# A change to a kernel

A Trainium2 kernel in raw Bass. Each change is traced through the code before it is run; then its result is given, and at the end why.

## The inputs

The reference program's inputs, by name, type and shape:

~~~text
L0_attn_x: float32 [8, 1024, 512]
L0_attn_Wq: float32 [512, 512]
L0_attn_Wk: float32 [512, 512]
L0_attn_Wv: float32 [512, 512]
L0_attn_Wo: float32 [512, 512]
L0_attn_bo: float32 [512]
L0_attn_wk_comp: float32 [16]
L0_attn_wv_comp: float32 [16]
L0_attn_pe: float32 [16, 512]
L0_attn_Wg: float32 [512, 3]
L0_attn_bg: float32 [3]
L0_ffn_base_W: float32 [512, 512]
L0_ffn_base_b: float32 [512]
L0_ffn_shared_A: float32 [16, 512]
L0_ffn_shared_B: float32 [512, 16]
L0_ffn_routed_A: float32 [6, 16, 512]
L0_ffn_routed_B: float32 [6, 512, 16]
L0_ffn_router_W: float32 [6, 512]
L0_ffn_router_b: float32 [6]
L0_c: float32 [8, 512]
L0_wmod: float32 [512, 3072]
~~~

## The kernel

This version passes the check below. Parts that the changes do not touch are left out, as marked.

~~~python
from contextlib import ExitStack
import numpy as np
import concourse.bass as bass
from concourse import mybir
F32 = mybir.dt.float32
F32R = mybir.dt.float32r
BF16 = mybir.dt.bfloat16
U32 = mybir.dt.uint32
ALU = mybir.AluOpType
ACT = mybir.ActivationFunctionType
AX = mybir.AxisListType
P = 128
B, S, D = 8, 1024, 512
NT = S // P
NC = D // P
H, HD = 16, 32
CB, NB = 16, 64
SB, TOPK = 8, 2
NSEL = SB * TOPK
CS = NSEL + NB
E, R = 6, 16
NZ = R + E * R
# ... lines 23 to 26 left out
C_ID, C_ROT, C_BLK, C_TOK, C_IO, C_WM, C_CM, C_END = np.cumsum(
    [0, P, NT * 2 * HD, 2 * (NB - 8) + 8, NT * NSEL, 8, 3 * P, NT * NB]).tolist()
def constants():
# ... lines 30 to 37 left out
    half = HD // 2
# ... lines 39 to 43 left out
    out[:, C_BLK:C_TOK] = np.arange(2 * (NB - 8) + 8)[None] - (NB - 8) == p[:, None] // CB
    out[:, C_TOK:C_IO] = (tok - np.arange(NSEL) % SB).reshape(P, -1)
    out[:, C_IO:C_WM] = np.arange(8)
    return out
N_FIRST = 2
# ... lines 49 to 58 stand in the diff
R_STEPS = 13
QUADS = 3 * NT
FIRST_ORDER = [("Q", 0), ("K", 1), ("QT", 0), ("G", 1), ("Y", 0), ("KT", 0),
               ("H2T", 0), ("Z", 1), ("F", 0), ("ZT", 1), ("V", 1), ("HT", 0)]
SLOT_ORDER = [("Y", 1), ("Q", 0), ("K", 1), ("QT", 0), ("G", 0), ("H2T", 0),
# ... lines 64 to 79 left out
SEGMENTS = {"pro": SETUP_UNITS + HEAD_UNITS + TURN_UNITS,
            "loop": units_of([FIRST_ORDER] + [SLOT_ORDER] * (NT - 2) + [TURN_ORDER]),
            "epi": units_of([END_FIRST_ORDER] + [END_SLOT_ORDER] * (NT - 2) + [LAST_ORDER])}
def m_unit(seg, b, name, t):
    i, bank = next((i, u[2]) for i, u in enumerate(SEGMENTS[seg]) if u[:2] == (name, t))
    before = sum(u[2] == bank for u in SEGMENTS[seg][:i])
    per = {s: sum(u[2] == bank for u in units) for s, units in SEGMENTS.items()}
# ... lines 87 to 92 left out
def group(g):
    return divmod(g, 2)
def head_column(half, j, i):
# ... lines 96 to 101 stand in the diff
    with ExitStack() as ctx:
        def sb(name, shape, dt=F32):
            return ctx.enter_context(nc.sbuf_tensor(name, shape, dt))
# ... lines 105 to 107 left out
        def sem(name):
            return ctx.enter_context(nc.semaphore(name))
        w_hi = sb("w_hi", [P, 3, NC, D], F32R)
        w_lo = sb("w_lo", [P, 3, NC, D], F32R)
        wo_s, wo_lo = sb_shared("wo_s", "wo_lo", [P, NC, D])
        wo_hi = sb("wo_hi", [P, NC, D], F32R)
        wbt_s, wbt_lo = sb_shared("wbt_s", "wbt_lo", [P, NC, D])
        wbt_hi = sb("wbt_hi", [P, NC, D], F32R)
        wa_s = sb("wa_s", [P, NC, NZ + E])
        wb_s = sb("wb_s", [NZ + 1, D])
        wg_s = sb("wg_s", [P, NC, 3])
        cst = sb("cst", [P, C_WM])
        ident = cst[:, C_ID:C_ROT]
# ... lines 121 to 128 left out
        csmask = sb("csmask", [P, NT, CS])
        wcol = sb("wcol", [P, 1])
        blkw = sb("blkw", [P, C_TOK - C_BLK])
        wrow = sb("wrow", [P, CB])
        peT = sb("peT", [P, NC, CB])
# ... lines 134 to 140 stand in the diff
        cT_s = sb("cT_s", [P, NC, B])
        silu = sb("silu", [P, 3, NC, B])
# ... lines 143 to 145 left out
        gbc = sb("gbc", [P, 3, D])
# ... lines 147 to 159 left out
        v_s = sb("v_s", [P, NT, D])
# ... lines 161 to 163 left out
        csv = sb("csv", [P, D])
        csk = sb("csk", [P, NC, CS])
        qs = sb("qs", [P, NC])
        imp = sb("imp", [1, NB])
        top = sb("top", [1, 8])
        topi = sb("topi", [1, 8], U32)
# ... lines 170 to 180 stand in the diff
        wmax = sb("wmax", [P, H])
        wden = sb("wden", [P, 3, H])
        pT = sb("pT", [P, 3, 2, 4, P])
        pT_prev, pT_own, pT_cs = pT[:, 0], pT[:, 1], pT[:, 2]
        aT, aT_lo = sb_shared("aT", "aT_lo", [P, NC, P])
        aT_hi = sb("aT_hi", [P, NC, P], F32R)
        xc = sb("xc", [P, 2, D])
        x1 = sb("x1", [P, D])
# ... lines 189 to 210 left out
        ps_s = ctx.enter_context(nc.psum_tensor("ps_s", [P, 4, 512], F32))
# ... lines 212 to 214 left out
        ps_t = ctx.enter_context(nc.psum_tensor("ps_t", [P, 4, P], F32))
        ps_o = ctx.enter_context(nc.psum_tensor("ps_o", [P, NC, P], F32))
        spare_t = ps_s[:, 0, :].rearrange("p (k n) -> p k n", k=4)
        ps_cv, ps_c = ps_s[:, 1, :], ps_s[:, 2, :]
        d_first, d_rest = sem("d_first"), sem("d_rest")
        d_w = sem("d_w")
        d_wo, d_wf = sem("d_wo"), sem("d_wf")
        d_mod = [sem("d_mod0"), sem("d_mod1")]
# ... lines 223 to 229 stand in the diff
        set_v, set_a, set_g = sem("set_v"), sem("set_a"), sem("set_g")
        m_full = [sem(f"m_full{i}") for i in range(5)]
# ... lines 232 to 235 left out
        tw_full, tc_full = sem("tw_full"), sem("tc_full")
        tw_done, tc_done = sem("tw_done"), sem("tc_done")
        pvw_done, pvc_done = sem("pvw_done"), sem("pvc_done")
        wr_ok = sem("wr_ok")
        cv_full, cv_done = sem("cv_full"), sem("cv_done")
# ... lines 241 to 243 left out
        cs_ok = sem("cs_ok")
        cs_exp = sem("cs_exp")
# ... lines 246 to 252 left out
        c_full, c_done = sem("c_full"), sem("c_done")
# ... lines 254 to 261 stand in the diff
        h2hi_ok, h2lo_ok = sem("h2hi_ok"), sem("h2lo_ok")
        r_ok, r_exp = sem("r_ok"), sem("r_exp")
        modc_ok, moda_ok = sem("modc_ok"), sem("moda_ok")
        whi_ok, wlo_ok = sem("whi_ok"), sem("wlo_ok")
        hhi_ok, hlo_ok = sem("hhi_ok"), sem("hlo_ok")
# ... lines 267 to 274 stand in the diff
            return ps_m[bank], m_done[bank]
# ... lines 276 to 278 left out
        def m_full_at(seg, b, name, t):
            bank, before = m_unit(seg, b, name, t)
            return m_full[bank], before + 2
        def m_done_at(seg, b, name, t):
            bank, before = m_unit(seg, b, name, t)
            return m_done[bank], before + 2
        def parts(t):
            return (0, NSEL), (NSEL, NSEL + blocks_seen(t))
        block = ctx.enter_context(nc.Block())
        @block.sync
        def _(sp):
# ... lines 290 to 303 left out
            def load_xa(T_former, b, t):
                if T_former is not None:
                    sp.wait_ge(rope_ok, 2 * T_former + 2)
                sp.dma_start(xa[:, t % 2, :], x[b, t * P:(t + 1) * P, :]).then_inc(d_xa[t % 2], 16)
            def load_xc(T, b, t):
                if T > 1:
# ... lines 310 to 319 stand in the diff
                sp.dma_start(wbt_s[:], wbt.rearrange("(c p) n -> p c n", p=P)).then_inc(d_wf, 16)
                sp.dma_start(wb_s[0:NZ, :], wb[0:NZ, :]).then_inc(d_wf, 16)
                sp.dma_start(wb_s[NZ:NZ + 1, :], wb[NZ:NZ + 1, :]).then_inc(d_wf, 16)
            load_xa(None, 0, 0)
            for i in range(3):
                sp.dma_start(w_stage[i], wqkv[:, i * D:(i + 1) * D].rearrange("(c p) n -> p c n", p=P)).then_inc(d_wqkv[i], 16)
# ... lines 326 to 342 left out
            def batch(b, a):
# ... lines 344 to 348 left out
                if a:
# ... lines 350 to 359 stand in the diff
            for b in range(B - 1):
                batch(b, True)
            batch(B - 1, False)
            sp.wait_ge(d_out, 16 * (B * NT + 1))
            sp.wait_ge(d_scr, 48)
        @block.tensor
        def _(pe_):
# ... lines 367 to 371 left out
            def mod_rows(i, chunks=range(NC)):
# ... lines 373 to 377 left out
                for c in chunks:
                    mm = pe_.matmul(ps[0:B, :], silu[:, 2, c, :], wm_ring[n % 2][:, c, :], start=(c == 0), stop=(c == NC - 1))
                if chunks[-1] == NC - 1:
                    mm.then_inc(full, 1)
            def mod_columns(name, i):
# ... lines 383 to 386 left out
                for k in range(2):
                    for c in range(NC):
                        n = (k * NC + c) * B
                        mm = pe_.transpose(ps[:, n:n + B], modr[:, k, c * P:(c + 1) * P], ident[0:B, 0:B])
# ... lines 391 to 408 left out
            def project(seg, b, t, name, col, chunks=range(NC)):
# ... lines 410 to 419 left out
                for c in chunks:
                    pe_.matmul(ps[:], h_hi[:, c, :], w_hi[:, col, c, :], start=(c == 0), stop=False)
                    pe_.matmul(ps[:], h_hi[:, c, :], w_lo[:, col, c, :], start=False, stop=False)
                    mm = pe_.matmul(ps[:], h_lo[:, c, :], w_hi[:, col, c, :], start=False, stop=(c == NC - 1))
                if c == NC - 1:
                    mm.then_inc(full, 1)
            def transpose_rot(seg, b, t, T, name, src, n):
# ... lines 427 to 429 left out
                for c in range(NC):
                    mm = pe_.transpose(ps[:, c * P:(c + 1) * P], src[:, c * P:(c + 1) * P], ident)
                mm.then_inc(full, 1)
            def gate_logits(seg, b, t, chunks=range(NC)):
# ... lines 434 to 438 left out
                for c in chunks:
                    mm = pe_.matmul(ps[:, 0:3], hT[:, c, :], wg_s[:, c, :], start=(c == 0), stop=(c == NC - 1))
# ... lines 441 to 462 stand in the diff
                pe_.wait_ge(b_ok, B_STEPS * ba + 3)
                for c in range(NC):
                    mm = pe_.matmul(ps_c[0:1, 0:NB], qs[:, c:c + 1], csk[:, c, NSEL:CS], start=(c == 0), stop=(c == NC - 1))
                mm.then_inc(c_full, 1)
            def spread_positions(ba):
                pe_.wait_ge(c_done, C_UNITS * ba + 2)
# ... lines 469 to 479 stand in the diff
                    pe_.wait_ge(tc_done, 4 * (NT * b + t) + 1)
            def cs_scores(b, t):
# ... lines 482 to 488 stand in the diff
                    for j in range(4):
                        rows = slice(HD * j, HD * j + HD)
                        mm = pe_.matmul(ps_s[:, j, c * CS:c * CS + n], qT[rows, c, t * P:(t + 1) * P], csk[rows, c, 0:n],
                                        start=True, stop=True, skip_group_check=True)
                mm.then_inc(s_full, 1)
            def window_scores(b, t, half):
                quad_free(b, t, half)
                k0, n = ((t - 1) * P, 2 * P) if t else (0, P)
                for i in range(2):
                    for j in range(4):
                        rows = slice(HD * j, HD * j + HD)
                        c = 2 * half + i
                        mm = pe_.matmul(ps_s[:, j, (i + 1) * 2 * P - n:(i + 1) * 2 * P], qT[rows, c, t * P:(t + 1) * P],
                                        kT[rows, c, k0:k0 + n], start=True, stop=True, skip_group_check=True)
                mm.then_inc(s_full, 1)
            def transpose_window(b, t, g):
                n = 4 * (NT * b + t) + g
                half, i = group(g)
# ... lines 507 to 510 left out
                for j in range(4):
                    mm = pe_.transpose(ps_t[:, j, :], pw[:, head_column(half, j, i), :], ident)
                mm.then_inc(tw_full, 1)
            def transpose_cs(b, t, g):
# ... lines 515 to 521 left out
                if former:
# ... lines 523 to 531 stand in the diff
                    cols = slice(P * c + HD * j, P * c + HD * j + HD)
                    mm = pe_.matmul(ps_o[HD * j:HD * j + HD, c, :], src[0:rows, cols], probs[0:rows, j, :], start=start, stop=stop,
                                    skip_group_check=True)
                return mm
            def window_values(b, t, g):
# ... lines 537 to 542 left out
                if t:
                    pe_.wait_ge(tw_done, 2 * n + 2)
                    add_values(g, v_s[:, t - 1, :], pT_prev[:, g % 2], True, False)
                pe_.wait_ge(tw_done, 2 * n + 3)
                add_values(g, v_s[:, t, :], pT_own[:, g % 2], False, False).then_inc(pvw_done, 1)
# ... lines 548 to 561 stand in the diff
            def output_low(seg, b, t, chunks=range(NC)):
                ps, full = m_target(seg, b, "Y", t)
                if chunks[0] == 0:
                    pe_.wait_ge(alo_ok, NT * b + t + 2)
                for c in chunks:
                    mm = pe_.matmul(ps[:], aT_lo[:, c, :], wo_hi[:, c, :], start=False, stop=(c == NC - 1))
                if c == NC - 1:
                    mm.then_inc(full, 1)
            def transpose_h2(seg, b, t):
# ... lines 571 to 573 left out
                for c in range(NC):
                    mm = pe_.transpose(ps[:, c * P:(c + 1) * P], xc[:, t % 2, c * P:(c + 1) * P], ident)
                mm.then_inc(full, 1)
            def lora_down(seg, b, t):
# ... lines 578 to 580 left out
                for c in range(NC):
                    mm = pe_.matmul(ps[:, 0:NZ + E], h2T[:, c, :], wa_s[:, c, :], start=(c == 0), stop=(c == NC - 1))
                mm.then_inc(full, 1)
            def transpose_z(seg, b, t):
                pe_.wait_ge(*m_free_at(seg, b, "ZT", t))
                ps, full = m_target(seg, b, "ZT", t)
                pe_.wait_ge(r_ok, R_STEPS * (NT * b + t + 1) + 1)
                pe_.transpose(ps[0:NZ + 1, 0:P], zr[:, :], ident).then_inc(full, 1)
            def feed(seg, b, t, chunks=range(NC)):
                ps, _ = m_target(seg, b, "F", t)
                if chunks[0] == 0:
# ... lines 592 to 599 stand in the diff
                ps, _ = m_target(seg, b, "F", t)
                if chunks[0] == 0:
                    pe_.wait_ge(h2lo_ok, NT * b + t + 2)
                for c in chunks:
                    pe_.matmul(ps[:], h2_lo[:, c, :], wbt_hi[:, c, :], start=False, stop=False)
# ... lines 605 to 612 stand in the diff
                Ta = NT * ba + t
# ... lines 614 to 705 left out
            def turn(seg, b):
# ... lines 707 to 730 left out
                transpose_window(ba, 0, 1)
# ... lines 732 to 738 stand in the diff
                    transpose_h2(seg, b, t)
# ... lines 740 to 746 left out
                spread_positions(ba)
# ... lines 748 to 754 stand in the diff
                    feed(seg, b, t, [1])
# ... lines 756 to 875 left out
        def _(act):
# ... lines 877 to 910 left out
            def h_scaled(seg, b, t, name, dst, mod, mod_sem, mod_count):
                act.wait_ge(*m_full_at(seg, b, name, t))
                ps, done = m_bank(seg, b, name, t)
# ... lines 914 to 925 left out
            def copy_v(seg, b, t):
                act.wait_ge(*m_full_at(seg, b, "V", t))
                ps, done = m_bank(seg, b, "V", t)
                act.activation(v_s[:, t, :], ps[:], ACT.Copy).then_inc(done, 1)
            def copy_qT(seg, b, t):
                act.wait_ge(*m_full_at(seg, b, "QT", t))
                ps, done = m_bank(seg, b, "QT", t)
                act.activation(qT[:, :, t * P:(t + 1) * P], ps[:].rearrange("p (c n) -> p c n", c=NC), ACT.Copy,
                               scale=float(SCALE)).then_inc(done, 1)
            def copy_kT(seg, b, t):
                act.wait_ge(*m_full_at(seg, b, "KT", t))
                ps, done = m_bank(seg, b, "KT", t)
                act.activation(kT[:, :, t * P:(t + 1) * P], ps[:].rearrange("p (c n) -> p c n", c=NC), ACT.Copy
                               ).then_inc(done, 1)
            def gate_exp(Ta):
                act.wait_ge(g_ok, G_STEPS * Ta + 2)
                act.activation(gl[:, 3:6], gl[:, 0:3], ACT.Exp, bias=gl[:, 6:7], accum_out=gl[:, 7:8]).then_inc(g_exp, 1)
# ... lines 943 to 952 stand in the diff
                    act.wait_ge(tw_full, 4 * T + 1)
                for j in range(4):
                    if j % 2 == 0:
                        act.wait_ge(wmax_ok, 4 * T + 2 * half + j // 2 + 2)
# ... lines 957 to 968 left out
            def copy_z(seg, b, t):
                act.wait_ge(*m_full_at(seg, b, "Z", t))
                ps, done = m_bank(seg, b, "Z", t)
                act.wait_ge(r_ok, R_STEPS * (NT * b + t) + 1)
                act.activation(zs[:, :], ps[:, 0:NZ + E], ACT.Copy).then_inc(done, 1)
            def router_exp(b, t):
                T = NT * b + t
                act.wait_ge(r_ok, R_STEPS * T + 3)
                act.activation(ro[:, 8:14], ro[:, 0:6], ACT.Exp, bias=ro[:, 6:7], accum_out=ro[:, 7:8]).then_inc(r_exp, 1)
            def copy_zT(seg, b, t):
                act.wait_ge(*m_full_at(seg, b, "ZT", t))
                ps, done = m_bank(seg, b, "ZT", t)
                act.activation(zT[:, :], ps[0:NZ + 1, 0:P], ACT.Copy).then_inc(done, 1)
            def probs_copy(b, t, g):
                n = 4 * (NT * b + t) + g
# ... lines 984 to 990 stand in the diff
                act.activation(aT_hi[:], ps_o[:], ACT.Copy).then_inc(ahi_ok, 1)
                act.activation(aT[:], ps_o[:], ACT.Copy).then_inc(o_done, 1)
# ... lines 993 to 1014 stand in the diff
                Ta = NT * ba + t
# ... lines 1016 to 1021 left out
                probs_copy(b, 0, 3)
# ... lines 1023 to 1029 stand in the diff
                probs_copy(b, 1, 0)
                probs_copy(b, 1, 1)
                copy_kT(seg, b, t)
                probs_copy(b, 1, 2)
                h_scaled(seg, b, t, "H2T", h2T, mod_c, modc_ok, b + 1)
# ... lines 1035 to 1069 left out
            def turn(seg, b):
# ... lines 1071 to 1079 left out
                if c2:
                    h_scaled(seg, b, t, "H2T", h2T, mod_c, modc_ok, b + 1)
                    split_h2(seg, b, t)
                copy_v(seg, b, t)
                if c2:
# ... lines 1085 to 1097 stand in the diff
                seg, b, Ta = "pro", 0, t
                mod_part(t)
                h_scaled(seg, b, t + 1, "HT", hT, mod_a, moda_ok, 1)
                gate_exp(t)
                split_h(seg, b, t + 1, t + 1, t)
# ... lines 1103 to 1108 stand in the diff
                probs_copy(b, 0, 0)
                window_exp(b, 1, 0)
                probs_copy(b, 0, 1)
                probs_copy(b, 0, 2)
                window_norm(b, 1, 0)
# ... lines 1114 to 1120 stand in the diff
                probs_copy(b, 1, 1)
                h_scaled(seg, b, t, "H2T", h2T, mod_c, modc_ok, b + 1)
# ... lines 1123 to 1168 left out
            for b in range(B - 1):
# ... lines 1170 to 1172 left out
                turn("loop", b)
            end_first("epi", B - 1)
            for s in range(2, NT):
                end_slot("epi", B - 1, s)
            last("epi", B - 1)
# ... lines 1178 to 1185 stand in the diff
            gp.wait_ge(set_g, SETUP_G + 1)
            def deviation_a(Ta):
# ... lines 1188 to 1195 left out
            def cs_subtract(b, t):
                T = NT * b + t
                gp.wait_ge(cs_ok, CS_STEPS * T + 4)
                for w, (lo, hi) in enumerate(parts(t)):
                    v = css[:, :, lo:hi]
                    gp.tensor_tensor(v, v, cm[:, w, :].unsqueeze(2).broadcast_to([P, H, hi - lo]), ALU.subtract
                                     ).then_inc(cs_shift, 1)
# ... lines 1203 to 1230 stand in the diff
            def lower_h2(b, t):
                gp.wait_ge(h2hi_ok, NT * b + t + 2)
                gp.tensor_tensor(h2_lo[:], h2T[:], h2_hi[:], ALU.subtract).then_inc(h2lo_ok, 1)
            def split_h(Ta):
                gp.wait_ge(hhi_ok, Ta + 2)
                gp.tensor_tensor(h_lo[:], hT[:], h_hi[:], ALU.subtract).then_inc(hlo_ok, 1)
# ... lines 1237 to 1243 stand in the diff
                gp.tensor_tensor(ra[:].rearrange("p (c m k) -> p c m k", c=NC, k=CB),
                                 kT[:, :, t * P:(t + 1) * P].rearrange("p c (m k) -> p c m k", k=CB),
                                 wrow[:].unsqueeze(1).unsqueeze(1).broadcast_to([P, NC, P // CB, CB]), ALU.mult
                                 ).then_inc(ckp_ok, 1)
            def first_slot(seg, b):
                t, ba = 0, b + 1
                Ta = NT * ba + t
# ... lines 1251 to 1261 stand in the diff
                lower_h2(b, t)
# ... lines 1263 to 1278 left out
            def turn(seg, b):
# ... lines 1280 to 1289 left out
                if c2:
# ... lines 1291 to 1299 stand in the diff
                rotate(seg, b, t, t, "K", kr)
                split_h(t + 1)
# ... lines 1302 to 1315 stand in the diff
            def end_slot(seg, b, s):
# ... lines 1317 to 1347 left out
        def _(dve):
            steps = [0]
            def setup(ins):
                steps[0] += 1
                ins.then_inc(set_v, 1)
                dve.wait_ge(set_v, steps[0] + 1)
# ... lines 1354 to 1362 left out
            def tables():
                setup(dve.tensor_copy(ident_b[:], ident))
                setup(dve.tensor_copy(later[:], masks[:, 0:P]))
                setup(dve.tensor_copy(keep_own[:], masks[:, P:2 * P]))
                setup(dve.tensor_copy(keep_prev[:], masks[:, 2 * P:3 * P]))
                setup(dve.memset(low[:], NEG))
                setup(dve.tensor_copy(csmask[:, :, NSEL:CS], masks[:, 3 * P:].rearrange("p (t n) -> p t n", t=NT)))
# ... lines 1370 to 1375 stand in the diff
                dve.wait_ge(*m_full_at("pro", 0, f"MOD{i}", 0))
                ps, done = m_bank("pro", 0, f"MOD{i}", 0)
                dve.tensor_copy(gpart[0], ps[0:B, :]).then_inc(done, 1)
                dve.wait_ge(*m_done_at("pro", 0, f"MOD{i}", 0))
                setup(dve.tensor_scalar(gpart[1], gpart[0], 0.0, 2.0, ALU.is_ge, ALU.mult))
# ... lines 1381 to 1411 left out
                dve.wait_ge(d_xa[tile_a % 2], 16 * (4 * (b + 1 if seg == "loop" else b) + tile_a // 2 + 1))
# ... lines 1413 to 1419 left out
            def rope(seg, b, t, name):
# ... lines 1421 to 1432 left out
                for e in range(2):
                    half = HD // 2
                    w = rot[:, t, HD + e * half:HD + (e + 1) * half].unsqueeze(1).broadcast_to([P, H, half])
                    ins = dve.tensor_tensor(r4[:, :, :, e], q4[:, :, :, 1 - e], w, ALU.mult)
# ... lines 1437 to 1474 left out
            def split_probs(b, t, g):
# ... lines 1476 to 1483 left out
                dve.copy_predicated(pT_own[:, g % 2], keep_own[:].unsqueeze(1).broadcast_to([P, 4, P]), ps_t[:]
                                    ).then_inc(tw_done, 1 if t else 2)
            def cs_mask(b, t):
# ... lines 1487 to 1493 stand in the diff
                                            ps_s[:, 2 * p:2 * p + 2, 0:4 * CS].rearrange("p j (c n) -> p j c n", c=4)[:, :, :, 0:n],
                                            mask, ALU.add)
                ins.then_inc(s_done, 1)
            def cs_max(b, t):
# ... lines 1498 to 1500 left out
                for w, (lo, hi) in enumerate(parts(t)):
                    dve.tensor_reduce(cm[:, w, :], css[:, :, lo:hi], AX.X, ALU.max).then_inc(cs_ok, 1)
                dve.wait_ge(cs_ok, base + 3)
                dve.tensor_scalar(cm[:], cm[:], FLOOR, None, ALU.max).then_inc(cs_ok, 1)
# ... lines 1505 to 1513 stand in the diff
                dve.reciprocal(cden[:, 2:4, :], cden[:, 0:2, :]).then_inc(cs_ok, 1)
                dve.wait_ge(cs_ok, base + 8)
                for w, g in ((2, 1), (3, 0)):
                    dve.tensor_scalar(cden[:, w, :], cden[:, w, :], gates[:, t, g:g + 1], None, ALU.mult).then_inc(cs_ok, 1)
            def residual(seg, b, t):
# ... lines 1519 to 1529 stand in the diff
                base = R_STEPS * T
# ... lines 1531 to 1533 left out
                if part == 0:
                    dve.wait_ge(*m_done_at(seg, b, "Z", t))
                    dve.tensor_tensor(logit, zs[:, NZ:NZ + E], rb_s[:], ALU.add).then_inc(r_ok, 1)
# ... lines 1537 to 1559 left out
                dve.scalar_tensor_tensor(out=chosen, in0=chosen, scalar=norm, in1=e, op0=ALU.mult, op1=ALU.mult
                                         ).then_inc(r_ok, 1)
                dve.wait_ge(r_ok, base + 13)
                dve.tensor_tensor(zr[:, R:NZ].rearrange("p (e r) -> p e r", e=E),
                                  zs[:, R:NZ].rearrange("p (e r) -> p e r", e=E),
                                  chosen.unsqueeze(2).broadcast_to([P, E, R]), ALU.mult).then_inc(r_ok, 1)
            def final(seg, b, t):
# ... lines 1567 to 1574 stand in the diff
            def sum_keys(Ta, t):
                dve.wait_ge(ckp_ok, Ta + 2)
                nb = P // CB
                dve.tensor_reduce(ckn[:, :, nb * t:nb * t + nb], ra[:].rearrange("p (c m k) -> p c m k", c=NC, k=CB),
                                  AX.X, ALU.add).then_inc(ckr_ok, 1)
# ... lines 1580 to 1789 left out
def kernel(L0_attn_x, L0_attn_Wq, L0_attn_Wk, L0_attn_Wv, L0_attn_Wo, L0_attn_bo, L0_attn_wk_comp, L0_attn_wv_comp,
# ... lines 1791 to 1816 left out
    ins = {k: nc.dram_tensor(f"{k}_in", a.shape, mybir.dt.from_np(a.dtype), kind="ExternalInput").ap()
           for k, a in arrays.items()}
    gscr = nc.dram_tensor("gate_rows", [3, B, D], F32, kind="Internal").ap()
# ... lines 1820 to 1823 left out
~~~

## The check

Each version is built for the chip and then run in the instruction-level simulator with its race detector on. The run must end, and the outputs must be finite and agree with the reference within bounds. A version can fail by a data race, a semaphore race, a deadlock, NaN or inf, wrong values, a read of memory that it has not written, or a refusal by the build. The simulator fills memory that was never written with NaN and refuses most reads of bytes that still belong to an earlier tile.

## Change 1, to the kernel above

~~~diff
--- before.py
+++ after.py
@@ -49,10 +49,10 @@
 N_REST = 1 + P // CB + 7
 MODS = (0, 1, 2, 5, 3, 4)
 SILU_STEPS = 3
-C_UNITS = 3
-GUARD_STEPS = 3 + 6 + 5 + 8 + 1
+C_UNITS = 2
+GUARD_STEPS = 3 + 6 + 6 + 8 + 1
 SETUP_V = GUARD_STEPS + 2
-SETUP_G = 6
+SETUP_G = 4
 CS_STEPS = 9
 G_STEPS = 3
 B_STEPS = 5 + 5 * TOPK
@@ -96,6 +96,8 @@
     return (half * 4 + j) * 2 + i
 def blocks_seen(t):
     return (t + 1) * (P // CB)
+def value_strip(t):
+    return divmod(NSEL + t * (P // CB), 32)
 def t_spare(t, g):
     return t > 0
 def program(nc, x, wqkv, wo, wbt, wa, wb, cT, wmod, bo, bg, rb, wcomp, pe, pet, wg, const, gscr, out):
@@ -134,7 +136,7 @@
         pewT = sb("pewT", [P, NC])
         ckn = sb("ckn", [P, NC, NB])
         pe_s = sb("pe_s", [P, D])
-        pew = sb("pew", [P, NB])
+        pew = sb("pew", [P, NSEL + 32])
         bg_s = sb("bg_s", [P, 3])
         rb_s = sb("rb_s", [P, E])
         ones = sb("ones", [1, P])
@@ -170,11 +172,10 @@
         pos = sb("pos", [1, 2])
         posb = sb("posb", [P, 2])
         held = sb("held", [P, 1])
-        onehot = sb("onehot", [P, TOPK, NSEL])
+        onehot = sb("onehot", [P, TOPK, 32])
         v_tiles = [ra, rbf]
         tokj = sb("tokj", [P, TOPK, SB])
         css = sb("css", [P, H, CS])
-        csp = sb("csp", [P, H, P])
         cm = sb("cm", [P, 2, H])
         cden = sb("cden", [P, 4, H])
         pw = sb("pw", [P, H, P])
@@ -223,7 +224,7 @@
         d_xa = [sem("d_xa0"), sem("d_xa1")]
         d_xc = [sem("d_xc0"), sem("d_xc1")]
         d_scr = sem("d_scr")
-        d_gbc = sem("d_gbc")
+        d_gbc = [sem(f"d_gbc{i}") for i in range(3)]
         d_out = sem("d_out")
         d_wqkv = [sem(f"d_wqkv{j}") for j in range(3)]
         started = sem("started")
@@ -254,8 +255,7 @@
         ckp_ok = sem("ckp_ok")
         ckr_ok = sem("ckr_ok")
         b_ok = sem("b_ok")
-        xb_ok = sem("xb_ok")
-        wo_ok, wf_ok, wb_ok = sem("wo_ok"), sem("wf_ok"), sem("wb_ok")
+        xb_ok, x1_ok, f_ok = sem("xb_ok"), sem("x1_ok"), sem("f_ok")
         wohi_ok, wolo_ok = sem("wohi_ok"), sem("wolo_ok")
         wfhi_ok, wflo_ok = sem("wfhi_ok"), sem("wflo_ok")
         ahi_ok, alo_ok = sem("ahi_ok"), sem("alo_ok")
@@ -267,8 +267,8 @@
         credited = (set_v, set_a, set_g, *m_full, *m_done, s_full, s_done, merged, tw_full, tc_full, tw_done,
                     tc_done, pvw_done, pvc_done, wr_ok, cv_full, cv_done, o_done,
                     wmax_ok, wn_ok, cs_ok, cs_exp, cs_shift, cs_norm, lna, lnc, lnap, lncp, rope_ok, qsum_ok, g_ok, g_exp,
-                    c_full, c_done, ckp_ok, ckr_ok, b_ok, xb_ok, wo_ok, wf_ok, r_ok, r_exp, modc_ok, moda_ok,
-                    whi_ok, wlo_ok, hhi_ok, hlo_ok, wb_ok, wohi_ok, wolo_ok, wfhi_ok, wflo_ok, ahi_ok, alo_ok,
+                    c_full, c_done, ckp_ok, ckr_ok, b_ok, xb_ok, x1_ok, f_ok, r_ok, r_exp, modc_ok, moda_ok,
+                    whi_ok, wlo_ok, hhi_ok, hlo_ok, wohi_ok, wolo_ok, wfhi_ok, wflo_ok, ahi_ok, alo_ok,
                     h2hi_ok, h2lo_ok)
         def m_bank(seg, b, name, t):
             bank, _ = m_unit(seg, b, name, t)
@@ -310,10 +310,14 @@
                     sp.wait_ge(d_out, 16 * T)
                 sp.dma_start(xc[:, t % 2, :], x[b, t * P:(t + 1) * P, :]).then_inc(d_xc[t % 2], 16)
             def load_gates(b):
-                sp.wait_ge(xb_ok, NT * b + 1)
-                sp.wait_ge(d_scr, 16 * 3)
-                for i in range(3):
-                    sp.dma_start(gbc[:, i, :], gscr[i, b, :].partition_broadcast(P)).then_inc(d_gbc, 16)
+                if b:
+                    sp.wait_ge(xb_ok, NT * b + 1)
+                else:
+                    sp.wait_ge(d_scr, 16 * 3)
+                for i in (2, 0, 1):
+                    if b and i < 2:
+                        sp.wait_ge(*m_done_at("loop", b - 1, ("Y", "F")[i], NT - 1))
+                    sp.dma_start(gbc[:, i, :], gscr[i, b, :].partition_broadcast(P)).then_inc(d_gbc[i], 16)
             def load_out():
                 sp.dma_start(wo_s[:], wo.rearrange("(c p) n -> p c n", p=P)).then_inc(d_wo, 16)
             def load_feed():
@@ -350,10 +354,6 @@
                     load_xa(NT * (b + 1) + NT - 2, (b + 2) % B, 0)
                     load_xc(NT * (b + 1), b + 1, 0)
                     load_gates(b + 1)
-                    sp.wait_ge(*m_full_at("loop", b, "Y", NT - 1))
-                    load_out()
-                    sp.wait_ge(*m_full_at("loop", b, "F", NT - 1))
-                    load_feed()
                     load_xc(NT * (b + 1) + 1, b + 1, 1)
             load_xc(0, 0, 0)
             load_xc(1, 0, 1)
@@ -441,22 +441,20 @@
                 if c == NC - 1:
                     mm.then_inc(full, 1)
             def compress(seg, b, ba, tiles):
-                half, per = NT // 2, NB // 2
-                strip = [ps_cv[NB + per * k:NB + per * (k + 1), :] for k in range(2)]
                 if tiles[0] == 0:
                     pe_.wait_ge(cv_done, ba + 1)
                     pe_.wait_ge(s_done, QUADS * ba + quad(0, 1) + 2)
-                    for k in range(2):
-                        pe_.matmul(strip[k], pew[:, 0:per], pe_s[:, :], start=True, stop=False, skip_group_check=True)
+                    for k in range(3):
+                        at = NSEL if k else 0
+                        pe_.matmul(ps_cv[32 * k:32 * k + 32, :], pew[:, at:at + 32], pe_s[:, :], start=True, stop=False,
+                                   skip_group_check=True)
                 for t in tiles:
-                    if t == half - 1:
+                    if t == NT - 1:
                         pe_.wait_ge(*m_done_at(seg, b, "V", NT - 1))
-                    off = NB - 8 - 8 * t
-                    for k in range(2):
-                        mm = pe_.matmul(strip[k], blkw[:, off:off + per], v_s[:, half * k + t, :], start=False,
-                                        stop=(t == half - 1), skip_group_check=True)
-                if t == half - 1:
-                    mm.then_inc(cv_full, 1)
+                    k, row = value_strip(t)
+                    off = NB - 8 - row
+                    pe_.matmul(ps_cv[32 * k:32 * k + 32, :], blkw[:, off:off + 32], v_s[:, t, :], start=False,
+                               stop=(t in (5, 7)), skip_group_check=True)
             def importance(ba):
                 pe_.wait_ge(s_done, QUADS * ba + quad(0, 1) + 2)
                 pe_.wait_ge(c_done, C_UNITS * ba + 1)
@@ -469,11 +467,11 @@
                 pe_.wait_ge(b_ok, B_STEPS * ba + 6)
                 pe_.matmul(ps_c[:, 0:2], ones[:, :], pos[:, :], start=True, stop=True).then_inc(c_full, 1)
             def select_values(ba):
-                pe_.wait_ge(c_done, C_UNITS * ba + 3)
                 pe_.wait_ge(b_ok, B_STEPS * ba + 5 + 3 * TOPK + 1)
                 for j, v_tile in enumerate(v_tiles):
-                    mm = pe_.matmul(ps_c[0:NSEL, :], onehot[:, j, :], v_tile[:, :], start=(j == 0), stop=(j == TOPK - 1))
-                mm.then_inc(c_full, 1)
+                    mm = pe_.matmul(ps_cv[0:32, :], onehot[:, j, :], v_tile[:, :], start=False, stop=(j == TOPK - 1),
+                                    skip_group_check=True)
+                mm.then_inc(cv_full, 1)
             def quad_free(b, t, what):
                 pe_.wait_ge(s_done, QUADS * b + quad(t, what) + 1)
                 if quad(t, what) % 3 == 0 and t != 1:
@@ -482,7 +480,7 @@
                 quad_free(b, t, "cs")
                 if t == 0:
                     pe_.wait_ge(cv_done, b + 2)
-                    pe_.wait_ge(c_done, C_UNITS * b + 4)
+                    pe_.wait_ge(c_done, C_UNITS * b + 3)
                     pe_.wait_ge(b_ok, B_STEPS * (b + 1) + 1)
                 n = NSEL + blocks_seen(t)
                 for c in range(NC):
@@ -523,9 +521,9 @@
                     pe_.wait_ge(tc_done, 4 * (NT * b + t) + former[-1] + 2)
                 pe_.wait_ge(cs_norm, 2 * (NT * b + t) + 3)
                 dst = spare_t if spare_bank else ps_t
-                rows = P - NB + blocks_seen(t)
+                rows = NSEL + blocks_seen(t)
                 for j in range(4):
-                    mm = pe_.transpose(dst[0:rows, j, :], csp[:, NC * j + g, 0:rows], ident)
+                    mm = pe_.transpose(dst[0:rows, j, :], css[:, NC * j + g, 0:rows], ident)
                 mm.then_inc(tc_full, 1)
             def add_values(c, src, probs, start, stop, rows=P):
                 for j in range(4):
@@ -548,14 +546,14 @@
             def cs_values(b, t, g):
                 n = 4 * (NT * b + t) + g
                 pe_.wait_ge(tc_done, n + 2)
-                add_values(g, csv, pT_cs[:, g % 2], False, True, P - NB + blocks_seen(t)).then_inc(pvc_done, 1)
+                add_values(g, csv, pT_cs[:, g % 2], False, True, NSEL + blocks_seen(t)).then_inc(pvc_done, 1)
             def output(seg, b, t, chunks=range(NC)):
                 ps, _ = m_target(seg, b, "Y", t)
                 if chunks[0] == 0:
                     pe_.wait_ge(*m_free_at(seg, b, "Y", t))
                     pe_.wait_ge(ahi_ok, NT * b + t + 2)
-                    if t == 0:
-                        pe_.wait_ge(wolo_ok, NC * (b + 1) + 1)
+                    if t == 0 and b == 0:
+                        pe_.wait_ge(wolo_ok, NC + 1)
                 for c in chunks:
                     pe_.matmul(ps[:], aT_hi[:, c, :], wo_hi[:, c, :], start=(c == 0), stop=False)
                     pe_.matmul(ps[:], aT_hi[:, c, :], wo_lo[:, c, :], start=False, stop=False)
@@ -592,8 +590,8 @@
                     pe_.wait_ge(*m_free_at(seg, b, "F", t))
                     pe_.wait_ge(h2hi_ok, NT * b + t + 2)
                 for c in chunks:
-                    if t == 0:
-                        pe_.wait_ge(wflo_ok, NC * b + c + 2)
+                    if t == 0 and b == 0:
+                        pe_.wait_ge(wflo_ok, c + 2)
                     pe_.matmul(ps[:], h2_hi[:, c, :], wbt_hi[:, c, :], start=(c == 0), stop=False)
                     pe_.matmul(ps[:], h2_hi[:, c, :], wbt_lo[:, c, :], start=False, stop=False)
             def feed_low(seg, b, t, chunks=range(NC)):
@@ -605,8 +603,8 @@
             def feed_up(seg, b, t):
                 ps, full = m_target(seg, b, "F", t)
                 pe_.wait_ge(*m_done_at(seg, b, "ZT", t))
-                if t == 0:
-                    pe_.wait_ge(wb_ok, b + 2)
+                if t == 0 and b == 0:
+                    pe_.wait_ge(d_wf, 48)
                 pe_.matmul(ps[:], zT[:, :], wb_s[:, :], start=False, stop=True).then_inc(full, 1)
             def first_slot(seg, b):
                 t, ba = 0, b + 1
@@ -732,7 +730,7 @@
                 transpose_rot(seg, b, t, Ta, "QT", ra, 1)
                 project(seg, b, t, "K", 1, [3])
                 window_values(ba, 0, 0)
-                compress(seg, b, ba, [0, 1])
+                compress(seg, b, ba, [0, 2, 6, 1, 3])
                 transpose_rot(seg, b, t, Ta, "KT", kr, 2)
                 project(seg, b, t, "V", 2, [0, 1])
                 if c2:
@@ -748,7 +746,7 @@
                 transpose_window(ba, 0, 3)
                 if c2:
                     feed(seg, b, t, [0])
-                compress(seg, b, ba, [2, 3])
+                compress(seg, b, ba, [4, 5, 7])
                 window_values(ba, 0, 1)
                 select_values(ba)
                 if c2:
@@ -943,10 +941,8 @@
             def cs_exps(b, t):
                 T = NT * b + t
                 act.wait_ge(cs_shift, 2 * T + 3)
-                act.wait_ge(tc_full, 4 * T + 1)
-                act.activation(csp[:, :, 0:NSEL], css[:, :, 0:NSEL], ACT.Exp).then_inc(cs_exp, 1)
-                n = blocks_seen(t)
-                act.activation(csp[:, :, P - NB:P - NB + n], css[:, :, NSEL:NSEL + n], ACT.Exp).then_inc(cs_exp, 1)
+                v = css[:, :, 0:NSEL + blocks_seen(t)]
+                act.activation(v, v, ACT.Exp).then_inc(cs_exp, 1)
             def window_exp(b, t, half):
                 T = NT * b + t
                 if half == 0:
@@ -984,7 +980,7 @@
                 act.wait_ge(tc_full, n + 2)
                 if g >= 2 or t > 0:
                     act.wait_ge(pvc_done, n)
-                rows = P - NB + blocks_seen(t)
+                rows = NSEL + blocks_seen(t)
                 act.activation(pT_cs[0:rows, g % 2], (spare_t if t_spare(t, g) else ps_t)[0:rows], ACT.Copy).then_inc(tc_done, 1)
             def copy_out(b, t):
                 act.wait_ge(pvc_done, 4 * (NT * b + t) + 5)
@@ -993,22 +989,19 @@
             def split_h2(seg, b, t):
                 act.wait_ge(*m_done_at(seg, b, "H2T", t))
                 act.activation(h2_hi[:], h2T[:], ACT.Copy).then_inc(h2hi_ok, 1)
-            def round_out(b):
-                for c in range(NC):
-                    act.wait_ge(wo_ok, NC * b + c + 2)
-                    act.activation(wo_hi[:, c, :], wo_s[:, c, :], ACT.Copy).then_inc(wohi_ok, 1)
-            def round_feed(b):
-                for c in range(NC):
-                    act.wait_ge(wf_ok, NC * b + c + 2)
-                    act.activation(wbt_hi[:, c, :], wbt_s[:, c, :], ACT.Copy).then_inc(wfhi_ok, 1)
+            def round_part(t):
+                for k in range(2 * t - 4, 2 * t - 2):
+                    if 0 <= k < NC:
+                        act.wait_ge(d_wo, 16)
+                        act.activation(wo_hi[:, k, :], wo_s[:, k, :], ACT.Copy).then_inc(wohi_ok, 1)
+                    elif NC <= k < 2 * NC:
+                        act.wait_ge(d_wf, 48)
+                        act.activation(wbt_hi[:, k - NC, :], wbt_s[:, k - NC, :], ACT.Copy).then_inc(wfhi_ok, 1)
             def copy_cv(ba):
                 act.wait_ge(cv_full, ba + 2)
-                act.activation(csv[P - NB:P, :], ps_cv[NB:P, :], ACT.Copy).then_inc(cv_done, 1)
-            def copy_selv(ba):
-                act.wait_ge(c_full, C_UNITS * ba + 4)
-                act.activation(csv[0:NSEL, :], ps_c[0:NSEL, :], ACT.Copy).then_inc(c_done, 1)
+                act.activation(csv[0:CS, :], ps_cv[0:CS, :], ACT.Copy).then_inc(cv_done, 1)
             def store(seg, b, t):
-                act.wait_ge(*m_done_at(seg, b, "F", t))
+                act.wait_ge(f_ok, NT * b + t + 2)
                 act.dma_start(out[b, t * P:(t + 1) * P, :], xc[:, t % 2, :]).then_inc(d_out, 16)
             def first_slot(seg, b):
                 t, ba = 0, b + 1
@@ -1023,7 +1016,6 @@
                 copy_qT(seg, b, t)
                 copy_out(b, 0)
                 window_norm(b, 1, 0)
-                round_feed(b)
                 gate_exp(Ta)
                 cs_exps(b, 1)
                 window_norm(b, 1, 1)
@@ -1085,13 +1077,11 @@
                     copy_z(seg, b, t)
                     router_exp(b, t)
                 copy_cv(ba)
-                copy_selv(ba)
                 if c2:
                     copy_zT(seg, b, t)
                 gate_exp(Ta)
                 h_scaled(seg, b, t + 1, "HT", hT, mod_a, moda_ok, ba + 2)
                 split_h(seg, b, t + 1, Ta + 1, t)
-                round_out(ba)
                 if c2:
                     store(seg, b, t)
             def head(t):
@@ -1103,6 +1093,7 @@
                 copy_v(seg, b, t)
                 copy_kT(seg, b, t)
                 copy_qT(seg, b, t)
+                round_part(t)
             def end_first(seg, b):
                 t = 0
                 cs_exps(b, 0)
@@ -1114,7 +1105,6 @@
                 probs_copy(b, 0, 3)
                 window_exp(b, 1, 1)
                 copy_out(b, 0)
-                round_feed(b)
                 window_norm(b, 1, 1)
                 cs_exps(b, 1)
                 probs_copy(b, 1, 0)
@@ -1178,8 +1168,6 @@
         @block.gpsimd
         def _(gp):
             gp.memset(power[:], -0.5).then_inc(set_g, 1)
-            gp.memset(csp[:], 0.0).then_inc(set_g, 1)
-            gp.memset(csv[:], 0.0).then_inc(set_g, 1)
             gp.memset(onehot[:], 0.0).then_inc(set_g, 1)
             gp.memset(ones[:], 1.0).then_inc(set_g, 1)
             gp.memset(zr[:], 1.0).then_inc(set_g, 1)
@@ -1203,28 +1191,19 @@
             def cs_normalise(b, t):
                 T = NT * b + t
                 gp.wait_ge(cs_ok, CS_STEPS * T + CS_STEPS + 1)
-                for lo, n, w in ((0, NSEL, 2), (P - NB, blocks_seen(t), 3)):
-                    v = csp[:, :, lo:lo + n]
-                    gp.tensor_tensor(v, v, cden[:, w, :].unsqueeze(2).broadcast_to([P, H, n]), ALU.mult
+                for w, (lo, hi) in enumerate(parts(t)):
+                    v = css[:, :, lo:hi]
+                    gp.tensor_tensor(v, v, cden[:, 2 + w, :].unsqueeze(2).broadcast_to([P, H, hi - lo]), ALU.mult
                                      ).then_inc(cs_norm, 1)
-            def scale_out(b):
-                gp.wait_ge(d_wo, 16 * (b + 1))
-                gp.wait_ge(d_gbc, 16 * (3 * b + 3))
-                for c in range(NC):
-                    gp.tensor_tensor(wo_s[:, c, :], wo_s[:, c, :], gbc[:, 0, :], ALU.mult).then_inc(wo_ok, 1)
-            def scale_feed(b):
-                gp.wait_ge(d_wf, 48 * (b + 1))
-                for c in range(NC):
-                    gp.tensor_tensor(wbt_s[:, c, :], wbt_s[:, c, :], gbc[:, 1, :], ALU.mult).then_inc(wf_ok, 1)
-                gp.tensor_tensor(wb_s[:, :], wb_s[:, :], gbc[0:NZ + 1, 1, :], ALU.mult).then_inc(wb_ok, 1)
-            def lower_out(b):
-                for c in range(NC):
-                    gp.wait_ge(wohi_ok, NC * b + c + 2)
-                    gp.tensor_tensor(wo_lo[:, c, :], wo_s[:, c, :], wo_hi[:, c, :], ALU.subtract).then_inc(wolo_ok, 1)
-            def lower_feed(b):
-                for c in range(NC):
-                    gp.wait_ge(wfhi_ok, NC * b + c + 2)
-                    gp.tensor_tensor(wbt_lo[:, c, :], wbt_s[:, c, :], wbt_hi[:, c, :], ALU.subtract).then_inc(wflo_ok, 1)
+            def lower_part(t):
+                for k in range(2 * t - 4, 2 * t - 2):
+                    if 0 <= k < NC:
+                        gp.wait_ge(wohi_ok, k + 2)
+                        gp.tensor_tensor(wo_lo[:, k, :], wo_s[:, k, :], wo_hi[:, k, :], ALU.subtract).then_inc(wolo_ok, 1)
+                    elif NC <= k < 2 * NC:
+                        c = k - NC
+                        gp.wait_ge(wfhi_ok, c + 2)
+                        gp.tensor_tensor(wbt_lo[:, c, :], wbt_s[:, c, :], wbt_hi[:, c, :], ALU.subtract).then_inc(wflo_ok, 1)
             def lower_a(b, t):
                 gp.wait_ge(o_done, NT * b + t + 2)
                 gp.tensor_tensor(aT_lo[:], aT[:], aT_hi[:], ALU.subtract).then_inc(alo_ok, 1)
@@ -1237,7 +1216,7 @@
             def residual_in(b, t):
                 gp.wait_ge(d_xc[t % 2], 16 * (4 * b + t // 2 + 1))
                 if t == 0:
-                    gp.wait_ge(d_gbc, 16 * (3 * b + 3))
+                    gp.wait_ge(d_gbc[2], 16 * (b + 1))
                 gp.tensor_tensor(xc[:, t % 2, :], xc[:, t % 2, :], gbc[:, 2, :], ALU.add).then_inc(xb_ok, 1)
             def weigh_keys(seg, b, t, Ta):
                 gp.wait_ge(*m_done_at(seg, b, "KT", t))
@@ -1251,11 +1230,9 @@
                 cs_normalise(b, 0)
                 residual_in(b, t)
                 rotate(seg, b, t, Ta, "Q", ra)
-                scale_feed(b)
                 cs_subtract(b, 1)
                 rotate(seg, b, t, Ta, "K", kr)
                 lower_a(b, 0)
-                lower_feed(b)
                 cs_normalise(b, 1)
                 deviation_c(NT * b + t)
                 weigh_keys(seg, b, t, Ta)
@@ -1291,9 +1268,7 @@
                     deviation_c(NT * b + t)
                     lower_h2(b, t)
                 weigh_keys(seg, b, t, Ta)
-                scale_out(ba)
                 cs_subtract(ba, 0)
-                lower_out(ba)
             def head(t):
                 seg, b, Ta = "pro", 0, t
                 rotate(seg, b, t, t, "Q", ra)
@@ -1302,14 +1277,13 @@
                 weigh_keys(seg, b, t, t)
                 if t + 2 < NT:
                     deviation_a(t + 2)
+                lower_part(t)
             def end_first(seg, b):
                 t = 0
                 cs_normalise(b, 0)
                 residual_in(b, t)
-                scale_feed(b)
                 lower_a(b, 0)
                 cs_subtract(b, 1)
-                lower_feed(b)
                 cs_normalise(b, 1)
                 deviation_c(NT * b + t)
                 lower_h2(b, t)
@@ -1370,6 +1344,7 @@
                 setup(dve.tensor_scalar(blkw[:], cst[:, C_BLK:C_TOK], wcol[:], None, ALU.mult))
                 setup(dve.memset(pew[:], 1.0))
                 setup(dve.tensor_scalar(pew[:], pew[:], wcol[:], None, ALU.mult))
+                setup(dve.memset(pew[:, 0:NSEL], 0.0))
                 setup(dve.tensor_tensor(peT[:], peT[:], wrow[:].unsqueeze(1).broadcast_to([P, NC, CB]), ALU.mult))
                 setup(dve.tensor_reduce(pewT[:], peT[:], AX.X, ALU.add))
             def gate_rows(k, i):
@@ -1487,7 +1462,7 @@
                 T = NT * b + t
                 n = NSEL + blocks_seen(t)
                 dve.wait_ge(s_full, QUADS * b + quad(t, "cs") + 2)
-                dve.wait_ge(cs_exp, 2 * T + 1)
+                dve.wait_ge(tc_full, 4 * T + 1)
                 mask = csmask[:, t, 0:n].unsqueeze(1).unsqueeze(1).broadcast_to([P, 2, 4, n])
                 for p in range(2):
                     ins = dve.tensor_tensor(css[:, 8 * p:8 * p + 8, 0:n].rearrange("p (j c) n -> p j c n", j=2),
@@ -1505,9 +1480,9 @@
             def cs_factor(b, t):
                 T = NT * b + t
                 base = CS_STEPS * T
-                dve.wait_ge(cs_exp, 2 * T + 3)
-                for w, (lo, n) in enumerate(((0, NSEL), (P - NB, blocks_seen(t)))):
-                    dve.tensor_reduce(cden[:, w, :], csp[:, :, lo:lo + n], AX.X, ALU.add).then_inc(cs_ok, 1)
+                dve.wait_ge(cs_exp, T + 2)
+                for w, (lo, hi) in enumerate(parts(t)):
+                    dve.tensor_reduce(cden[:, w, :], css[:, :, lo:hi], AX.X, ALU.add).then_inc(cs_ok, 1)
                 dve.wait_ge(cs_ok, base + 6)
                 dve.tensor_scalar(cden[:, 0:2, :], cden[:, 0:2, :], 1e-30, None, ALU.max).then_inc(cs_ok, 1)
                 dve.wait_ge(cs_ok, base + 7)
@@ -1519,11 +1494,14 @@
                 T = NT * b + t
                 dve.wait_ge(*m_full_at(seg, b, "Y", t))
                 ps, done = m_bank(seg, b, "Y", t)
-                if t:
-                    dve.wait_ge(*m_done_at(seg, b, "F", t - 1))
+                if t == 0:
+                    dve.wait_ge(d_gbc[0], 16 * (b + 1))
+                dve.wait_ge(f_ok, T + 1)
+                dve.tensor_tensor(x1[:], ps[:], gbc[:, 0, :], ALU.mult).then_inc(done, 1)
+                dve.wait_ge(*m_done_at(seg, b, "Y", t))
                 dve.wait_ge(xb_ok, T + 2)
-                dve.tensor_tensor(x1[:], ps[:], xc[:, t % 2, :], ALU.add).then_inc(done, 1)
-                dve.wait_ge(*m_done_at(seg, b, "Y", t))
+                dve.tensor_tensor(x1[:], x1[:], xc[:, t % 2, :], ALU.add).then_inc(x1_ok, 1)
+                dve.wait_ge(x1_ok, T + 2)
                 ln_stats(x1[:], stc, mvc, vec, lnc, T)
             def router(seg, b, t, part):
                 T = NT * b + t
@@ -1567,8 +1545,11 @@
                 T = NT * b + t
                 dve.wait_ge(*m_full_at(seg, b, "F", t))
                 ps, done = m_bank(seg, b, "F", t)
-                dve.wait_ge(d_out, 16 * (T + 1))
-                dve.tensor_tensor(xc[:, t % 2, :], ps[:], x1[:], ALU.add).then_inc(done, 1)
+                if t == 0:
+                    dve.wait_ge(d_gbc[1], 16 * (b + 1))
+                dve.tensor_tensor(xc[:, t % 2, :], ps[:], gbc[:, 1, :], ALU.mult).then_inc(done, 1)
+                dve.wait_ge(*m_done_at(seg, b, "F", t))
+                dve.tensor_tensor(xc[:, t % 2, :], xc[:, t % 2, :], x1[:], ALU.add).then_inc(f_ok, 1)
             def split_low(Ta):
                 dve.wait_ge(hhi_ok, Ta + 2)
                 dve.tensor_tensor(h_lo[:], hT[:], h_hi[:], ALU.subtract).then_inc(hlo_ok, 1)
~~~

### Trace

1. Hunks in order.
- Constants: `C_UNITS` 3 to 2, a `GUARD_STEPS` term 5 to 6, `SETUP_G` 6 to 4. New `value_strip`.
- `pew` becomes 48 wide, `onehot` 32 wide, and `csp` goes. `d_gbc` becomes three semaphores. `x1_ok` and `f_ok` are new; `xb_ok` stays; `wo_ok`, `wf_ok`, `wb_ok` go.
- SP: `load_gates` is reordered and given waits; the per-batch weight reloads go.
- PE: `compress` uses three 32-row strips of `ps_cv`, and `select_values` adds into strip 0. `cs_scores`, `transpose_cs`, `cs_values`, `output`, `feed`, `feed_up` change waits or rows.
- ACT: `cs_exps` works in place in `css`. `round_part` replaces the two rounds, `copy_cv` takes 80 rows, `copy_selv` goes, and `store` waits on `f_ok`.
- Pool: two memsets and the weight scaling go; `lower_part` comes.
- DVE: gates are applied in `residual` and `final`; the `d_out` wait in `final` goes.

2. Setup counts. Pool's removed memsets are `csp` and `csv`; six minus two is 4. DVE adds `setup(dve.memset(pew[:, 0:NSEL], 0.0))`, one step, matching 5 to 6. `setup` waits for each step, so this memset follows the scaling of `pew`.

3. Do the strips hold the right rows? `value_strip` gives t=0 (0,16), t=1 (0,24), t=2 (1,0), t=5 (1,24), t=6 (2,0), t=7 (2,8). `off = NB - 8 - row` is 56 at row 0 and 32 at row 24. `blkw` has 120 columns and the last read ends at 88. Column off+m is set where m = row + p//16, which is correct. `pew[:, at:at + 32]` ends at 48, its width. Strip 0 starts with zeros in rows 0 to 15, and `select_values` adds there.

4. Do the three `start=True` clear each other? The Trainium skill's page "PSUM — Partial Sum Buffer" says the cleared region is the bank times the 32-partition quadrants written. Strips at 0, 32 and 64 are separate quadrants, and each start precedes its accumulations. The `select_values` group is 32 wide and adds over all of strip 0, so `onehot` columns 16 to 31 must be zero. Pool's `gp.memset(onehot[:], 0.0)` zeroes them; the DVE writes to `onehot` are left out. Rows 80 to 95 are not copied.

5. Is tile 6 of `v_s` ready now that it is read in the first `compress` call? In `compress`, an explicit wait for `v_s` exists only before t=7. On PE, `transpose_rot(... "QT" ...)` and a K projection precede it; their bank-free lines and bank lists are left out. In `head`, ACT issues `copy_v` before `copy_kT` and `copy_qT`, so a wait for tile 6's QT copy covers it. The printed lines do not show a violation.

6. `C_UNITS`: the remaining `c_full` units per batch are importance and positions. `cs_scores` waits for `C_UNITS * b + 3`, which is credit 1 plus both units of batch b. `cv_full` rises once, in `select_values`; `copy_cv` waits ba+2; `cs_scores` waits `cv_done` b+2. These agree.

7. `css` in place: `cs_mask` waits `tc_full` 4T+1, so tile T-1's transposes have finished. One exp increment gives `cs_exp` T+2, as `cs_factor` waits. `cs_normalise` waits 9T+10, after the sums. `transpose_cs` waits 2T+3, after two increments. Rows 0 to 16+blocks are all written; for t=0 that is 24, for t=7 80. `csv[0:CS]` is written before its first read, so the lost memsets leave no NaN.

8. Weights: `round_part` and `lower_part` use k=2t-4 and 2t-3. t=2 gives 0,1; t=3 gives 2,3; t=4 gives 4,5; t=5 gives 6,7. `output` waits `wolo_ok` 5, `feed` waits c+2, `feed_up` waits `d_wf` 48. Later batches no longer overwrite these buffers. The first calls of `load_out` and `load_feed` are left out.

9. Gates: `load_gates(b+1)` waits `xb_ok` 8(b+1)+1 before rewriting `gbc` row 2, the Y done before row 0 and the F done before row 1. The first multiply of `residual` and of `final` carries those increments. Each `d_gbc[i]` has one load per batch, and the next waits for the readers of the former. That closes.

10. `residual` waits `f_ok` T+1, so `final` of T-1 has read `x1` before it is overwritten. Its add waits for the multiply through `m_done_at`, and `ln_stats` waits `x1_ok` T+2. One PSUM input per instruction is legal.

11. The removed line `dve.wait_ge(d_out, 16 * (T + 1))`: what did it order? `d_out` is a single semaphore for every store, with an initial 16 implied by the closing wait `16 * (B * NT + 1)`. With it, `final(T)` ran after stores 0 to T-1 had landed, and store T followed `final(T)`. At most one store was in flight.

12. Who still waits on it? `load_xc` has `sp.wait_ge(d_out, 16 * T)`, meant to prove stores 0 to T-2 landed so that slot T%2 of `xc` is free. Take T=4: it needs 64, the initial 16 plus stores 0, 1, 2. Can store 3 be issued before store 2 has landed? Store 3 waits `f_ok` 5, from `final(3)`. That needs `xb_ok` from `residual_in(3)`, hence `load_xc(3)`, which waited `d_out` 48: stores 0 and 1 only. Nothing there waits for store 2.

13. Does another chain close it? ACT issues both stores in order, but "DMA: Bandwidth & Descriptors" in the Trainium skill says completion is not FIFO per issuing engine, and that two DMAs in flight on one semaphore can let a wait pass early. Some increments of store 3 can thus stand in for store 2's at the wait for 64. SP's own wait could order store 3 through a later `xa` load, but the last batch is `batch(B - 1, False)`, which apparently loads no further `xa`; its inner lines are left out. In that epilogue `residual`, `feed` and `final` depend on no later load. The wait is ambiguous, and a `load_xc` let through early would also overwrite bytes store 2 is reading.

14. Weighing. Values, counts, rows and operands agree. The fault is the loss of the single-flight order on `d_out`: `load_xc`'s wait can be met by increments of two unordered stores. The following `xc` overwrite is a consequence of the same gap and would be met after the wait. What stays open is how strictly the detector treats two stores of one queue. The forecast is a semaphore race.

Verdict before the run: it fails with a semaphore race (chance of passing: 30 in 100).

### Result

The version failed with a semaphore race.

~~~text
SemaphoreRace: Activation (I-17633) increments semaphore 115:d_out from 32 to 48 and is not ordered after SP (I-173)'s wait for it >= 32, which can be met by Activation (I-17546) (incremented it to 32) and also by this update: on hardware the wait may pass after either.
~~~

## Trying a fix

Steps 11 to 13 found it. The wait for 32 on `d_out` is `load_xc` at T=2; I-17546 is store 0, I-17633 store 1. Each store must follow its predecessor's landing; a wait in `store` supplies that without returning it to `final`.

~~~diff
--- before.py
+++ after.py
@@ -1003,4 +1003,5 @@
             def store(seg, b, t):
                 act.wait_ge(f_ok, NT * b + t + 2)
+                act.wait_ge(d_out, 16 * (NT * b + t + 1))
                 act.dma_start(out[b, t * P:(t + 1) * P, :], xc[:, t % 2, :]).then_inc(d_out, 16)
             def first_slot(seg, b):
~~~

Store T now waits for the initial 16 plus stores 0 to T-1, so its increment comes after every increment that the wait of `load_xc` counts. The awaited stores stand earlier on the same queue, so no cycle arises. The initial 16 is likely given in left-out lines, as the old wait in `final` needed it. A second fault hidden by this one, in the reworked strips or gate loads, is the main remaining risk. Chance of passing: 80 in 100.

The patched version passed the check.

The patched version passed the check; it was not run on a chip. The patch cures the fault. It gives up two stores in flight, and ACT's later work now waits for the former store. "Each store must follow its predecessor's landing" is too strong: one semaphore per slot of `xc` would also do. The same wait in `final` would pass as a place for it, but it keeps that same order. That 32 belongs to T=2 and that `d_out` starts with 16 lean on left-out lines.

## Why change 1 failed

The rule comes from the message and from the Trainium skill's page "DMA: Bandwidth & Descriptors": two DMAs in flight on one semaphore can meet a wait early. Before the change, `dve.wait_ge(d_out, 16 * (T + 1))` in `final` held back each store until the earlier ones had landed.

On a chip, by the same page, SP could pass early and load new `x` over bytes that store 0 is still reading. Harm is possible, though the two stores must overlap; not run.

The trace in hindsight. The forecast was right. Steps 11 and 12 decided it and hold, by asking what the removed `d_out` wait ordered.

Step 12 worked T=4, where 64 is the initial 16 plus stores 0 to 2. The counting is right, but the message reports >= 32, which is likely T=2.

Step 13's argument for the last batch, "apparently loads no further `xa`", rested on left-out lines. It was not needed: the reported wait is likely at T=2, in batch 0. Steps 5 and 8 also leaned on left-out lines.

The result settles step 14's doubt about two stores of one queue: the detector does object. The patched version's pass settles step 5 for the simulator.

To carry over. When a change drops a wait on a semaphore that several DMAs increment, check whether that wait also kept the next DMA from being issued before the former landed, and see for every other wait on that semaphore that each increment it does not count is ordered after the wait or after the increments it counts.
